# Group-norm multi-head attention followed by top-256 token attention, with residual adds

A Trainium2 kernel in Tile, and a series of changes to it. Each change is traced through the code, then its result is given.

`layer0` runs 64 units (8 batches, 4 head pairs, 2 query halves) as a software pipeline: the text `SLOT` gives the step order of one unit, and a suffix + or - takes a step from the next or the previous unit. Side work (projections, output projections, preparation of the next layer) passes through one PSUM bank of tag `g` in `fill`/`empty` pairs, at most five per unit. The end of `layer0` (`side`, `begin_layer1`, `finish`) also does the early steps of batch 0 for `layer1`: token rows, norms, value rows and rank counts. `layer1` ranks tokens by squared norm, gathers 256 of them, attends among them and writes the rows back. The TensorE, VectorE, ScalarE and GpSimd instructions keep code order through `manual_schedule(engines=ORDERED)`, while tile slots and generated semaphores order everything else.

## The inputs

The reference program's inputs, by name, type and shape:

~~~text
x: float32 [8, 512, 32, 32]
L0_conv_gn_w: float32 [512]
L0_conv_gn_b: float32 [512]
L0_conv_qkv_w: float32 [1536, 512]
L0_conv_qkv_b: float32 [1536]
L0_conv_proj_w: float32 [512, 512]
L0_conv_proj_b: float32 [512]
L1_conv_wq: float32 [512, 512]
L1_conv_wk: float32 [512, 512]
L1_conv_wv: float32 [512, 512]
L1_conv_wo: float32 [512, 512]
L1_conv_ln_w: float32 [512]
L1_conv_ln_b: float32 [512]
~~~

## The kernel

This version passes the check below.

~~~python
from contextlib import ExitStack
import concourse.bass as bass
import concourse.tile as tile
from concourse import mybir
from concourse.bass import ts
from concourse.masks import make_identity, make_lower_triangular
from concourse._compat import with_exitstack
F32 = mybir.dt.float32
BF16 = mybir.dt.bfloat16
AF = mybir.ActivationFunctionType
ALU = mybir.AluOpType
AX = mybir.AxisListType
PSUM = bass.MemoryType.PSUM
DRAM = bass.MemoryType.DRAM
P = 128
B = 8
C = 512
N = 1024
CT = C // P
NB = N // P
NH = 2
HALF = N // NH
HEADS = 8
HD = 64
NPAIR = HEADS // 2
GROUP = 16
TOP = 256
RT = TOP // P
GN_EPS = 1e-5
LN_EPS = 1e-5
QK_SCALE = HD ** -0.5
SEL_SCALE = C ** -0.5
CLIP = 80.0
XT = 4
ET = mybir.EngineType
ORDERED = {ET.PE, ET.DVE, ET.Activation, ET.Pool}
F32_MAX = 3.4028234663852886e38
SLOT = """
take- sc0+ sc1+ spread inv- empty0 keep1+ fill1 keep0+ sub1 sub0 val6- exp1 sc2+ max1+
exp0 sc3+ sub3 div- empty1 sub7 sub4 fill2 keep2+ max3+ exp3 val0 max2+ val1 exp7 exp4
add1 add3 keep3+ add4 sub5 val3 sc4+ sc5+ empty2 fill3 exp5 val7 add7 empty3 sub2 keep5+
val5 max4+ val4 max5+ sub6 fill4 keep4+ empty4 add5 exp2 sc6+ max6+ exp6 sc7+ add2 keep6+
max7+ add6 keep7+ fill0+ turn+ den neg+ val2
"""
BATCH = """
vkeep6- square1 inv-- put4 put2 holder- add3--- keep1 square2 back4--- att0-- att1-- who-
row6 put1 row0 add4--- row7 keep0 back7--- square0 row3 keep6 attk0-- put0 square3 vo0 row5
vput7- square6 getx- vput4- attk1-- keep3 square7 square5 add7--- vput5- back6--- keep7
finite vo1 attput-- add6--- vput0- vkeep0 keep5 spread1 spread0 selt1- fetch1-- imp1 imp0
count2 fetch0-- put6 selt0- count5 vo3 count7 vkeep1 selk1- selk0- qk1- count6 count3 qk0-
fetch5-- qk2- vput6- vput3- stats0- stats1- vput2- qk3- root0- stats2- root2- fetch2-- norm0-
vkeep3 put5 norm2- vput1- root1- vo4 vkeep4 stats3- fetch3-- norm1- vo2 root3- back0--
fetch6-- fetch4-- norm3- fetch7-- normt1- normt0- count4 vkeep2 add0-- put3 put7 back5--
normt2- normt3- scale2- scale3- row4+ add5-- back1-- scale1- count0 back2-- vo5 scale0-
count1 square4+ keep4+ place score0- score1- clip- back3-- vo6 vkeep5 pick0 add1-- exp- vo7
getv- add2-- pick1 row2+ probt- vkeep7 row1+ probk- keep2+
"""
END = """
vput7-- put2- keep1- add3---- square1- att0--- put1- holder-- inv--- who-- row0- vkeep6--
back4---- square2- row6- attk0--- row3- back7---- add7---- att1--- square0- back6----
add4---- row7- keep0- put4- square6- row5- keep6- keep7- attk1--- vo1- vo0- vput0-- put0-
getx-- square3- square5- add6---- keep3- attput--- square7- fetch1--- keep5- finite- selt1--
spread0- spread1- vkeep1- imp1- vput5-- imp0- put6- selt0-- fetch6--- count5- fetch5---
selk0-- fetch3--- selk1-- vo3- qk0-- count7- vkeep0- count6- count3- qk1-- fetch0--- put5-
qk2-- stats1-- stats0-- root1-- fetch2--- vkeep3- back0--- root0-- vo4- qk3-- stats2--
count2- fetch4--- root2-- norm0-- vput0- norm1-- vkeep4- put3- add0--- stats3-- root3--
normt0-- vo2- vput2-- norm2-- vput4-- vput6-- normt1-- row4 scale1-- norm3-- normt2--
normt3-- vput1-- vkeep2- scale2-- scale0-- square4 keep4 fetch7--- scale3-- count1- vo5-
count0- score1-- back5--- score0-- put7- add5--- clip-- vput3-- vo6- count4- place- vo7-
vkeep5- exp-- pick0- vkeep7- back3--- row1 probt-- vkeep6- back1--- inv-- add1--- probk--
row2 keep1 square2 square1 back2--- getv-- put1 back4--- att0-- add3--- add2--- vput1- keep2
row7 pick1- row0 row3 row6 put4 holder- keep0 square7 square3 back7--- put2 keep7 attk0--
add4--- who- add7--- att1-- row5 getx- square5 vo0 keep3 square0 attk1-- attput-- fetch5--
fetch4-- square6 put0 vput5- vo1 back6--- fetch1-- finite keep6 selt1- selt0- keep5 spread0
vkeep0 spread1 imp0 imp1 selk0- add6--- selk1- vo3 vput7- vput3- count2 vkeep1 fetch2--
count5 fetch0-- fetch3-- fetch7-- put5 count3 qk0- stats0- qk1- root0- count7 qk2- stats1-
norm0- count6 root1- qk3- put3 vkeep3 stats2- stats3- vo2 vo4 put6 root2- root3- back0--
norm3- norm2- norm1- fetch6-- vkeep2 count0 add0-- normt2- back5-- vput4- vput6- vkeep4
normt1- normt3- scale2- vput4 normt0- add5-- scale3- scale1- vo5 scale0- score1- put7 vput2-
count1 count4 place back1-- pick1 score0- back2-- vo6 vkeep5 clip- add2-- pick0 vo7 holder
exp- probt- add1-- vput0 vkeep6 getv- vkeep7 probk- back3-- back4-- who back6-- att1- att0-
inv- back7-- attk0- attk1- vput2 getx add3-- selt0 add4-- attput- selk0 add7-- fetch0-
fetch7- selt1 selk1 vput6 fetch3- qk0 stats0 add6-- qk2 fetch1- qk1 root0 fetch2- stats2
root2 norm2 stats1 root1 qk3 fetch6- norm0 back0- stats3 vput7 norm1 normt1 root3 vput3 norm3
fetch4- vput1 normt2 fetch5- scale2 vput5 back1- normt3 scale3 normt0 scale1 scale0 add0-
add1- getv score0 score1 clip back4- back5- back3- exp back6- probt probk att0 inv att1 attk0
attk1 add4- attput add6- back7- fetch2 fetch3 fetch0 add5- fetch1 fetch4 back2 fetch6 add3-
add2 back2- back6 fetch7 back4 fetch5 add2- add6 add7- back0 back3 add0 add4 add3 back5 add5
back1 back7 add7 add1
"""
def in_order(text):
    steps = []
    for word in text.split():
        name = word.rstrip("+-")
        ahead = word.count("+") - word.count("-")
        kind = name.rstrip("0123456789")
        steps.append((kind, ahead, int(name[len(kind):] or 0)))
    return steps
@with_exitstack
def attention_then_topk_attention(
    ctx: ExitStack,
    tc: tile.TileContext,
    x: bass.AP,
    gn_w: bass.AP,
    gn_b: bass.AP,
    qkv_wT: bass.AP,
    qkv_b: bass.AP,
    v_b: bass.AP,
    proj_wT: bass.AP,
    proj_b: bass.AP,
    wqT: bass.AP,
    wkT: bass.AP,
    wvT: bass.AP,
    woT: bass.AP,
    ln_w: bass.AP,
    ln_b: bass.AP,
    out: bass.AP,
):
    nc = tc.nc
    const = ctx.enter_context(tc.tile_pool(name="const", bufs=1))
    dram = ctx.enter_context(tc.tile_pool(name="dram", bufs=1, space=DRAM))
    x1_dram = [dram.tile([P, CT, N], F32, tag=f"x1d{b}", name=f"x1d{b}") for b in range(B)]
    ident = const.tile([P, P], F32, tag="ident", name="ident")
    make_identity(nc, ident)
    def vector_of(src, cols, name):
        t = const.tile([P, cols], F32, tag=name, name=name)
        nc.scalar.dma_start(t, src)
        return t
    def rsqrt(pool, v, cols, eps, name):
        ve = pool.tile([P, cols], F32, tag="rs_ve", name=f"rs_ve_{name}")
        nc.vector.tensor_scalar_add(ve, v, eps)
        y = pool.tile([P, cols], F32, tag="rs_y", name=f"rs_y_{name}")
        nc.scalar.activation(y, ve, AF.Sqrt)
        nc.vector.reciprocal(y, y)
        t = pool.tile([P, cols], F32, tag="rs_t", name=f"rs_t_{name}")
        nc.vector.tensor_mul(t, y, y)
        nc.vector.tensor_mul(t, t, ve)
        nc.vector.tensor_scalar(t, t, -0.5, 1.5, ALU.mult, ALU.add)
        r = pool.tile([P, cols], F32, tag="rs_r", name=f"rs_r_{name}")
        nc.vector.tensor_mul(r, y, t)
        return r
    xp = ctx.enter_context(tc.tile_pool(name="xp", bufs=1))
    wide = ctx.enter_context(tc.tile_pool(name="wide", bufs=1))
    keep_pool = ctx.enter_context(tc.tile_pool(name="r1", bufs=2))
    x_dram = [dram.tile([N, C], F32, tag=f"sx{b}", name=f"sx{b}") for b in range(B)]
    v_dram = [dram.tile([N, C], F32, tag=f"sv{b}", name=f"sv{b}") for b in range(B)]
    a_dram = [dram.tile([TOP, C], F32, tag=f"sa{b}", name=f"sa{b}") for b in range(B)]
    lw = vector_of(ln_w, CT, "lw")
    lb = vector_of(ln_b, CT, "lb")
    before = const.tile([P, P], F32, tag="before", name="before")
    iota_f = const.tile([P, TOP], F32, tag="iota_f", name="iota_f")
    token = const.tile([P, NB, 2], BF16, tag="token", name="token")
    def constants():
        make_lower_triangular(nc, before, val=1.0, diag=False)
        nc.gpsimd.iota(
            iota_f, pattern=[[1, TOP]], base=0, channel_multiplier=0,
            allow_small_or_imprecise_dtypes=True,
        )
        part = const.tile([P, 2, NB], F32, tag="part", name="part")
        nc.gpsimd.iota(
            part[:, 0, :], pattern=[[0, NB]], base=0, channel_multiplier=1,
            allow_small_or_imprecise_dtypes=True,
        )
        nc.gpsimd.iota(
            part[:, 1, :], pattern=[[P, NB]], base=0, channel_multiplier=0,
            allow_small_or_imprecise_dtypes=True,
        )
        nc.vector.tensor_copy(token, part.rearrange("p k a -> p a k"))
    def load_x1(b):
        if b % 2:
            t = pools["x2"].tile([P, CT, N], F32, tag="x2", name=f"x1_{b}")
        else:
            t = xp.tile([P, CT, N], F32, tag="x1", name=f"x1_{b}")
        for c in range(CT):
            nc.sync.dma_start(t[:, c, :], x1_dram[b][:, c, :])
        x1[b] = t
    def load_layer1():
        t = wide.tile([P, CT, 3 * C], F32, tag="w3", name="w1")
        for i, (name, src) in enumerate((("q", wqT), ("k", wkT), ("vo", None))):
            w[name] = t[:, :, ts(i, C)]
        load_x1(0)
        for name, src in (("q", wqT), ("k", wkT)):
            nc.sync.dma_start(w[name], src.rearrange("(k p) o -> p k o", p=P))
    tiles, pools, x1, w = {}, {"r1": keep_pool}, {}, {}
    def bank(key):
        if key not in tiles:
            tiles[key] = pools["g"].tile(
                [P, C], F32, tag="g", name="b_" + "_".join(map(str, key))
            )
        return tiles[key]
    def get(pool, key, shape, tag, bufs, dtype=F32):
        if key not in tiles:
            name = "_".join(map(str, key))
            tiles[key] = pools[pool].tile(shape, dtype, tag=tag, name=name, bufs=bufs)
        return tiles[key]
    def row(b, j):
        pt = bank(("pt", b, j))
        for c in range(CT):
            nc.tensor.transpose(pt[:, ts(c, P)], x1[b][:, c, ts(j, P)], ident)
    def square(b, j):
        norm = get("r1", ("norm", b), [P, NB], "norm", 2)
        sq = keep_pool.tile([P, C], F32, tag="sq", name=f"sq_{b}_{j}", bufs=1)
        nc.scalar.activation(sq, tiles["pt", b, j], AF.Square, accum_out=norm[:, j : j + 1])
    def keep_row(b, j):
        nc.scalar.copy(get("r1", ("xT", b, j), [P, C], "xT", XT), tiles["pt", b, j])
    def put(b, j):
        nc.scalar.dma_start(x_dram[b][ts(j, P), :], tiles["xT", b, j])
    def finite(b, _):
        norm = tiles["norm", b]
        fin = keep_pool.tile([P, NB], F32, tag="fin", name=f"fin_{b}")
        nc.vector.tensor_scalar(fin, norm, 0.0, F32_MAX, ALU.max, ALU.min)
        col = get("r1", ("col", b), [P, NB], "col", 2)
        nc.vector.scalar_tensor_tensor(col, norm, F32_MAX, fin, ALU.is_le, ALU.mult)
    def spread_row(b, j):
        pi = bank(("pi", b, j))
        for i in range(NB // 2):
            nb = j * (NB // 2) + i
            nc.tensor.transpose(
                pi[:, ts(i, P)], tiles["col", b][:, nb : nb + 1].broadcast_to([P, P]), ident
            )
    def imp(b, j):
        t = get("rp", ("imp", b), [P, N], "imp", 1)
        nc.scalar.copy(t[:, ts(j, HALF)], tiles["pi", b, j])
    def count(b, j):
        cnt = get("r1", ("count", b), [P, 3, NB], "count", 2)
        imps = tiles["imp", b]
        mine = tiles["col", b][:, j : j + 1]
        lo, hi = j * P, (j + 1) * P
        junk = tiles.get("junk")
        if junk is None:
            junk = pools["rp"].tile([P, N], F32, tag="junk", name=f"junk_{b}_{j}", bufs=1)
        if lo:
            nc.vector.tensor_scalar(
                junk[:, :lo], imps[:, :lo], mine, None, ALU.is_ge, ALU.add,
                accum_out=cnt[:, 0, j : j + 1],
            )
        else:
            nc.vector.memset(cnt[:, 0, 0:1], 0.0)
        nc.vector.tensor_scalar(
            junk[:, lo:], imps[:, lo:], mine, None, ALU.is_gt, ALU.add,
            accum_out=cnt[:, 1, j : j + 1],
        )
        nc.vector.scalar_tensor_tensor(
            junk[:, lo:hi], imps[:, lo:hi], mine, before, ALU.is_equal, ALU.mult,
            accum_out=cnt[:, 2, j : j + 1],
        )
    def vo(b, j):
        pv = bank(("pv", b, j))
        for k in range(CT):
            nc.tensor.matmul(
                pv, x1[b][:, k, ts(j, P)], w["vo"][:, k, :],
                start=(k == 0), stop=(k == CT - 1),
            )
    def vkeep(b, j):
        if ("V", b) not in tiles:
            if b % 3:
                tiles["V", b] = pools["up"].tile([P, NB, C], F32, tag=f"V{b % 3}", name=f"V_{b}")
            else:
                tiles["V", b] = xp.tile([P, CT, N], F32, tag="x0", name=f"V_{b}").rearrange(
                    "p c (a n) -> p (c a) n", n=C
                )
        V = tiles["V", b]
        nc.scalar.copy(V[:, j, :], tiles["pv", b, j])
    def vput(b, j):
        nc.scalar.dma_start(v_dram[b][ts(j, P), :], tiles["V", b][:, j, :])
    def place(b, _):
        cnt = tiles["count", b]
        t = get("rp", ("place", b), [P, NB], "place", 2)
        nc.vector.tensor_add(t, cnt[:, 0, :], cnt[:, 1, :])
        nc.vector.tensor_add(t, t, cnt[:, 2, :])
        nc.vector.tensor_copy(get("rp", ("at", b), [P, NB], "at", 4, mybir.dt.uint32), t)
    def pick(b, j):
        for i in range(NB // 2):
            nb = j * (NB // 2) + i
            t = get("rp", ("pick", b, nb), [P, TOP], "pick", NB, BF16)
            nc.vector.tensor_scalar(
                t, iota_f, tiles["place", b][:, nb : nb + 1], None, ALU.is_equal
            )
    def holder(b, _):
        pn = bank(("pn", b))
        for rb in range(RT):
            for nb in range(NB):
                nc.tensor.matmul(
                    pn[:, ts(rb, 2)], tiles["pick", b, nb][:, ts(rb, P)], token[:, nb, :],
                    start=(nb == 0), stop=(nb == NB - 1),
                )
    def who(b, _):
        f = pools["rp"].tile([P, RT], F32, tag="who", name=f"who_{b}")
        pn = tiles["pn", b][:, : 2 * RT].rearrange("p (r k) -> p r k", k=2)
        nc.vector.tensor_reduce(f, pn, AX.X, ALU.add)
        nc.vector.tensor_copy(get("rp", ("who", b), [P, RT], "holder", 2, mybir.dt.uint32), f)
    def gather(name, pool, src):
        def step(b, _):
            t = get(pool, (name, b), [P, RT, C], name, 2)
            for rb in range(RT):
                nc.gpsimd.indirect_dma_start(
                    t[:, rb, :], None, src[b][:, :],
                    bass.IndirectOffsetOnAxis(
                        ap=tiles["who", b][:, rb : rb + 1], axis=0
                    ),
                    bounds_check=N - 1, oob_is_err=False,
                )
        return step
    def selt(b, j):
        pt = bank(("st", b, j)).rearrange("p (a n) -> p a n", n=TOP)
        for a in range(2):
            for rb in range(RT):
                nc.tensor.transpose(
                    pt[:, a, ts(rb, P)], tiles["sel", b][:, rb, ts(2 * j + a, P)], ident
                )
    def selk(b, j):
        t = get("mp", ("selT", b), [P, CT, TOP], "selT", 1)
        nc.scalar.copy(
            t[:, 2 * j : 2 * j + 2, :],
            tiles["st", b, j].rearrange("p (a n) -> p a n", n=TOP),
        )
    def qk(b, i):
        which, rb = divmod(i, RT)
        pp = bank(("pp", b, i))
        for k in range(CT):
            nc.tensor.matmul(
                pp, tiles["selT", b][:, k, ts(rb, P)], w["qk"[which]][:, k, :],
                start=(k == 0), stop=(k == CT - 1),
            )
    def stats(b, i):
        bs = pools["mp"].tile([P, 6], F32, tag="bs", name=f"lbs_{b}_{i}", bufs=4)
        nc.vector.bn_stats(bs, tiles["pp", b, i])
        mv = get("mp", ("mv", b, i), [P, 2], "mv", 6)
        nc.vector.bn_aggr(mv, bs)
        nc.vector.tensor_scalar_add(
            get("mp", ("ve", b, i), [P, 1], "ve", 6), mv[:, 1:2], LN_EPS
        )
    def root(b, i):
        nc.scalar.activation(
            get("mp", ("sd", b, i), [P, 1], "sd", 6), tiles["ve", b, i], AF.Sqrt
        )
    def normal(b, i):
        which, rb = divmod(i, RT)
        ve, y = tiles["ve", b, i], tiles["sd", b, i]
        nc.vector.reciprocal(y, y)
        t = pools["mp"].tile([P, 1], F32, tag="nt", name=f"nt_{b}_{i}", bufs=4)
        nc.vector.tensor_mul(t, y, y)
        nc.vector.tensor_mul(t, t, ve)
        nc.vector.tensor_scalar(t, t, -0.5, 1.5, ALU.mult, ALU.add)
        nc.vector.tensor_mul(t, t, y)
        rows_ = get("mp", ("rows", b, which), [P, RT, C], "rows", 2)
        nc.vector.tensor_scalar(
            rows_[:, rb, :], tiles["pp", b, i], tiles["mv", b, i][:, 0:1], t,
            ALU.subtract, ALU.mult,
        )
    def normt(b, i):
        which, c2 = divmod(i, CT // 2)
        pt = bank(("nt", b, i)).rearrange("p (a n) -> p a n", n=TOP)
        for a in range(2):
            for rb in range(RT):
                nc.tensor.transpose(
                    pt[:, a, ts(rb, P)],
                    tiles["rows", b, which][:, rb, ts(2 * c2 + a, P)], ident,
                )
    def scale(b, i):
        which, c2 = divmod(i, CT // 2)
        pt = tiles["nt", b, i].rearrange("p (a n) -> p a n", n=TOP)
        t = get("mp", ("t", b, which), [P, CT, TOP], "t" + "qk"[which], 1)
        for a in range(2):
            c = 2 * c2 + a
            if which == 0:
                nc.scalar.activation(
                    t[:, c, :], pt[:, a, :], AF.Identity,
                    bias=lb[:, c : c + 1], scale=lw[:, c : c + 1],
                )
            else:
                nc.vector.tensor_scalar(
                    t[:, c, :], pt[:, a, :], lw[:, c : c + 1], lb[:, c : c + 1],
                    ALU.mult, ALU.add,
                )
    def score(b, rb):
        if ("sc", b) not in tiles:
            bank(("sc", b))
        psc = tiles["sc", b].rearrange("p (a n) -> p a n", n=TOP)
        for k in range(CT):
            nc.tensor.matmul(
                psc[:, rb, :], tiles["t", b, 0][:, k, ts(rb, P)], tiles["t", b, 1][:, k, :],
                start=(k == 0), stop=(k == CT - 1),
            )
    def clip(b, _):
        psc = tiles["sc", b].rearrange("p (a n) -> p a n", n=TOP)
        fin = pools["mp"].tile([P, RT, TOP], F32, tag="sfin", name=f"sfin_{b}", bufs=1)
        nc.vector.tensor_scalar(fin, psc, 0.0, 0.0, ALU.mult, ALU.is_equal)
        s = get("mp", ("s", b), [P, RT, TOP], "s", 1)
        nc.vector.tensor_scalar(s, psc, SEL_SCALE, CLIP, ALU.mult, ALU.min)
        nc.vector.scalar_tensor_tensor(s, s, -CLIP, fin, ALU.max, ALU.mult)
        nc.vector.tensor_reduce(
            get("mp", ("nm", b), [P, RT], "nm", 2), s, AX.X, ALU.max, negate=True
        )
    def exp(b, _):
        s, den = tiles["s", b], get("mp", ("den", b), [P, RT], "den", 2)
        for rb in range(RT):
            nc.scalar.activation(
                s[:, rb, :], s[:, rb, :], AF.Exp, bias=tiles["nm", b][:, rb : rb + 1],
                accum_out=den[:, rb : rb + 1],
            )
    def inv(b, _):
        nc.vector.reciprocal(tiles["den", b], tiles["den", b])
    def probt(b, _):
        pt = bank(("ppt", b)).rearrange("p (a n) -> p a n", n=TOP)
        for jb in range(RT):
            for rb in range(RT):
                nc.tensor.transpose(
                    pt[:, jb, ts(rb, P)], tiles["s", b][:, rb, ts(jb, P)], ident
                )
    def probk(b, _):
        nc.scalar.copy(
            get("mp", ("sT", b), [P, RT, TOP], "sT", 1),
            tiles["ppt", b].rearrange("p (a n) -> p a n", n=TOP),
        )
    def att(b, rb):
        pa = bank(("pa", b, rb))
        for jb in range(RT):
            nc.tensor.matmul(
                pa, tiles["sT", b][:, jb, ts(rb, P)], tiles["vs", b][:, jb, :],
                start=(jb == 0), stop=(jb == RT - 1),
            )
    def attk(b, rb):
        t = get("mp", ("att", b), [P, RT, C], "att", 1)
        nc.vector.tensor_scalar_mul(
            t[:, rb, :], tiles["pa", b, rb], tiles["den", b][:, rb : rb + 1]
        )
    def attput(b, _):
        nc.sync.dma_start(
            a_dram[b].rearrange("(r p) c -> p r c", p=P), tiles["att", b]
        )
    def fetch(b, j):
        nc.gpsimd.indirect_dma_start(
            tiles["V", b][:, j, :], None, a_dram[b][:, :],
            bass.IndirectOffsetOnAxis(ap=tiles["at", b][:, j : j + 1], axis=0),
            bounds_check=TOP - 1, oob_is_err=False,
        )
    def residual(b, i):
        ct, hf = divmod(i, NH)
        t = get("op", ("y", b, i), [P, HALF], "y", 6)
        nc.sync.dma_start(t, x1_dram[b][:, ct, ts(hf, HALF)])
    def back(b, i):
        ct, hf = divmod(i, NH)
        po = bank(("po", b, i))
        for j in range(HALF // P):
            nc.tensor.transpose(
                po[:, ts(j, P)],
                tiles["V", b][:, hf * (HALF // P) + j, ts(ct, P)], ident,
            )
    def add(b, i):
        ct, hf = divmod(i, NH)
        y = tiles["y", b, i]
        nc.vector.tensor_add(y, tiles["po", b, i], y)
        nc.sync.dma_start(out[b, ts(ct, P), ts(hf, HALF)], y)
    STEPS1 = {
        "row": row, "square": square, "keep": keep_row, "put": put, "finite": finite,
        "spread": spread_row, "imp": imp, "count": count, "vo": vo, "vkeep": vkeep,
        "vput": vput, "place": place, "pick": pick, "holder": holder, "who": who,
        "getx": gather("sel", "mp", x_dram), "getv": gather("vs", "mp", v_dram),
        "selt": selt, "selk": selk, "qk": qk, "stats": stats, "root": root,
        "norm": normal, "normt": normt, "scale": scale, "score": score, "clip": clip,
        "exp": exp, "inv": inv, "probt": probt, "probk": probk, "att": att,
        "attk": attk, "attput": attput, "fetch": fetch, "back": back, "add": add,
    }
    EARLY = {"row", "square", "keep", "put", "finite", "spread", "imp", "count", "vo", "vkeep", "vput"}
    def layer1():
        with ExitStack() as st:
            for name, bufs in (("x2", 1), ("rp", 2), ("up", 1), ("mp", 2), ("op", 3)):
                pools[name] = st.enter_context(tc.tile_pool(name=f"{name}_1", bufs=bufs))
            pools["g"] = st.enter_context(tc.tile_pool(name="ps_g1", bufs=8, space=PSUM))
            order = in_order(BATCH)
            steps = []
            for t in range(-1, B - 2):
                if 0 <= t:
                    steps.append(("load", t + 1, 0))
                steps += [
                    (name, t + ahead, i) for name, ahead, i in order
                    if 0 <= t + ahead and (t + ahead or name not in EARLY)
                ]
            steps.append(("load", B - 1, 0))
            steps += [(name, B - 1 + ahead, i) for name, ahead, i in in_order(END)]
            loads = iter([(b, i) for name, b, i in steps if name == "add"])
            with tc.manual_schedule(engines=ORDERED):
                for _ in range(4):
                    residual(*next(loads))
                for name, b, i in steps:
                    if name == "load":
                        load_x1(b)
                        continue
                    STEPS1[name](b, i)
                    if name == "add":
                        for one in [next(loads, None)]:
                            if one:
                                residual(*one)
    def layer0():
        with ExitStack() as st:
            qp = st.enter_context(tc.tile_pool(name="qp", bufs=2))
            wpool = st.enter_context(tc.tile_pool(name="w0", bufs=1))
            vp = st.enter_context(tc.tile_pool(name="vp", bufs=2))
            op = st.enter_context(tc.tile_pool(name="op0", bufs=NPAIR + 2))
            ep = st.enter_context(tc.tile_pool(name="ep", bufs=14))
            mp = st.enter_context(tc.tile_pool(name="mp0", bufs=1))
            ap = st.enter_context(tc.tile_pool(name="ap", bufs=2))
            rp = st.enter_context(tc.tile_pool(name="rp0", bufs=2))
            sp = st.enter_context(tc.tile_pool(name="sp", bufs=2))
            ps_m = st.enter_context(tc.tile_pool(name="ps_m", bufs=1, space=PSUM))
            ps_s = st.enter_context(tc.tile_pool(name="ps_s", bufs=2, space=PSUM))
            ps_a = st.enter_context(tc.tile_pool(name="ps_a", bufs=1, space=PSUM))
            ps_g = st.enter_context(tc.tile_pool(name="ps_g", bufs=1, space=PSUM))
            def load_x(b):
                t = xp.tile([P, CT, N], F32, tag=f"x{b % 2}", name=f"x_{b}")
                for c in range(CT):
                    nc.sync.dma_start(t[:, c, :], x[b, ts(c, P), :])
                return t
            hs = {0: load_x(0)}
            gw = vector_of(gn_w, CT, "gw")
            gb = vector_of(gn_b, CT, "gb")
            wqkv = wide.tile([P, CT, 3 * C], F32, tag="w3", name="wqkv")
            wsrc = qkv_wT.rearrange("(k p) o -> p k o", p=P)
            for part in range(3):
                nc.sync.dma_start(wqkv[:, :, ts(part, C)], wsrc[:, :, ts(part, C)])
            bqkv = vector_of(qkv_b, 3 * CT, "bqkv")
            wp = wpool.tile([P, CT, C], F32, tag="wp", name="wp")
            nc.sync.dma_start(wp, proj_wT.rearrange("(k p) o -> p k o", p=P))
            bp = vector_of(proj_b, CT, "bp")
            gmat = wpool.tile([P, P], F32, tag="gmat", name="gmat")
            g3 = gmat.rearrange("p (g j) -> p g j", j=GROUP)
            nc.gpsimd.memset(gmat, 1.0 / GROUP)
            nc.gpsimd.affine_select(
                out=g3, in_=g3, compare_op=ALU.is_ge, fill=0.0, base=0,
                pattern=[[-GROUP, P // GROUP], [0, GROUP]], channel_multiplier=1,
            )
            nc.gpsimd.affine_select(
                out=g3, in_=g3, compare_op=ALU.is_ge, fill=0.0, base=GROUP - 1,
                pattern=[[GROUP, P // GROUP], [0, GROUP]], channel_multiplier=-1,
            )
            ones0 = wpool.tile([P, P], F32, tag="ones0", name="ones0")
            nc.gpsimd.memset(ones0, 1.0)
            vs, qs, ks, os = {}, {}, {}, {}
            raw, high, sums, avs, dens, gns, groups, resid = {}, {}, {}, {}, {}, {}, {}, {}
            def norm_stats(b, c):
                if c == 0:
                    gns[b] = sp.tile([P, CT, 2], F32, tag="mv", name=f"mv_{b}")
                bs = sp.tile([P, NH, 6], F32, tag="bs", name=f"bs_{b}_{c}")
                for hf in range(NH):
                    nc.vector.bn_stats(bs[:, hf, :], hs[b][:, c, ts(hf, HALF)])
                nc.vector.bn_aggr(gns[b][:, c, :], bs)
            def norm_mean(b):
                mv = gns[b]
                pm = ps_g.tile([P, HALF], F32, tag="g", name=f"pm_{b}")
                nc.tensor.matmul(pm[:, :CT], gmat, mv[:, :, 0], start=True, stop=True)
                gm = sp.tile([P, CT], F32, tag="gm", name=f"gm_{b}")
                nc.vector.tensor_copy(gm, pm[:, :CT])
                d = sp.tile([P, CT], F32, tag="gd", name=f"gd_{b}")
                nc.vector.tensor_sub(d, mv[:, :, 0], gm)
                nc.vector.tensor_mul(d, d, d)
                nc.vector.tensor_add(d, d, mv[:, :, 1])
                gns[b] = gm, d
            def norm_apply(b):
                xt = hs[b]
                gm, d = gns.pop(b)
                pv = ps_g.tile([P, HALF], F32, tag="g", name=f"pv_{b}")
                nc.tensor.matmul(pv[:, :CT], gmat, d, start=True, stop=True)
                rstd = rsqrt(sp, pv[:, :CT], CT, GN_EPS, f"gn{b}")
                sc = sp.tile([P, CT], F32, tag="gsc", name=f"gsc_{b}")
                nc.vector.tensor_mul(sc, rstd, gw)
                sh = sp.tile([P, CT], F32, tag="gsh", name=f"gsh_{b}")
                nc.vector.tensor_mul(sh, gm, sc)
                nc.vector.tensor_sub(sh, gb, sh)
                for c in range(CT):
                    nc.vector.tensor_scalar(
                        xt[:, c, :], xt[:, c, :], sc[:, c : c + 1], sh[:, c : c + 1],
                        ALU.mult, ALU.add,
                    )
            def project(p, which, hf):
                b, hp = divmod(p, NPAIR)
                all_ = (qs, ks)[which]
                ot = which * CT + hp
                def fill(pq):
                    for k in range(CT):
                        nc.tensor.matmul(
                            pq, wqkv[:, k, ts(ot, P)], hs[b][:, k, ts(hf, HALF)],
                            start=(k == 0), stop=(k == CT - 1),
                        )
                def empty(pq):
                    if hf == 0:
                        all_[p] = qp.tile([P, N], F32, tag="qk"[which], name=f"{'qk'[which]}_{p}")
                    nc.scalar.activation(
                        all_[p][:, ts(hf, HALF)], pq, AF.Identity, bias=bqkv[:, ot : ot + 1],
                    )
                return fill, empty
            def v_tokens(m, part):
                b, hm = divmod(m, NPAIR // 2)
                def fill(pv):
                    for j in range(2):
                        for k in range(CT):
                            nc.tensor.matmul(
                                pv[:, ts(j, 2 * P)], hs[b][:, k, ts(2 * part + j, P)],
                                wqkv[:, k, 2 * C + hm * 2 * P : 2 * C + (hm + 1) * 2 * P],
                                start=(k == 0), stop=(k == CT - 1),
                            )
                def empty(pv):
                    if part == 0:
                        vs[m] = vp.tile([P, NB, 2 * P], F32, tag="v", name=f"v_{m}")
                    nc.scalar.copy(
                        vs[m][:, ts(part, 2), :], pv.rearrange("p (a c) -> p a c", c=2 * P)
                    )
                return fill, empty
            def project_out(b, mt, hf):
                def fill(po):
                    for k in range(CT):
                        nc.tensor.matmul(
                            po, wp[:, k, ts(mt, P)], os[b * NPAIR + k][:, ts(hf, HALF)],
                            start=(k == 0), stop=(k == CT - 1),
                        )
                def empty(po):
                    xr = resid.pop((b, mt, hf))
                    nc.vector.scalar_tensor_tensor(
                        xr, po, pb[:, mt : mt + 1], xr, ALU.add, ALU.add,
                    )
                    nc.sync.dma_start(x1_dram[b][:, mt, ts(hf, HALF)], xr)
                return fill, empty
            def load_residual(b, mt, hf):
                xr = rp.tile([P, HALF], F32, tag="xr", name=f"xr_{b}_{mt}_{hf}")
                nc.sync.dma_start(xr, x[b, ts(mt, P), ts(hf, HALF)])
                resid[b, mt, hf] = xr
            pb = wpool.tile([P, CT], F32, tag="pb", name="pb")
            def bias_out(mt):
                def fill(pt):
                    for k in range(CT):
                        nc.tensor.matmul(
                            pt[:, :1], wp[:, k, ts(mt, P)],
                            bqkv[:, 2 * CT + k : 2 * CT + k + 1],
                            start=(k == 0), stop=(k == CT - 1),
                        )
                def empty(pt):
                    nc.vector.tensor_add(pb[:, mt : mt + 1], pt[:, :1], bp[:, mt : mt + 1])
                return fill, empty
            PAIRS = B * NPAIR
            UNITS = PAIRS * NH
            def side(t):
                todo = []
                p, hf = divmod(t, NH)
                b, at = divmod(t, NPAIR * NH)
                m, part = divmod(t, 2 * NH)
                if hf == 0 and p + 1 < PAIRS:
                    todo += [project(p + 1, 1, h) for h in range(NH)]
                if hf == 1 and p + 2 < PAIRS:
                    todo += [project(p + 2, 0, h) for h in range(NH)]
                if m + 1 < PAIRS // 2:
                    todo.append(v_tokens(m + 1, part))
                if 1 <= at <= CT:
                    if b:
                        todo += [project_out(b - 1, at - 1, h) for h in range(NH)]
                    else:
                        todo.append(bias_out(at - 1))
                if t == UNITS - 3:
                    todo += [turned_values(mt) for mt in range(CT)] + [joint(0)]
                if t == UNITS - 2:
                    todo += [joint(c) for c in range(1, CT)] + [token_rows(j) for j in range(2)]
                if t == UNITS - 1:
                    todo += [token_rows(j) for j in range(2, 7)]
                return todo
            def turned_values(mt):
                def fill(pt):
                    for c in range(CT):
                        nc.tensor.transpose(pt[:, ts(c, P)], pair[:, c, ts(mt, P)], ident)
                def empty(pt):
                    if mt == 0:
                        tiles["wvn"] = vp.tile([P, NB, 2 * P], F32, tag="v", name="wvn").rearrange(
                            "p (m a) c -> p m (a c)", m=CT
                        )
                    nc.scalar.copy(tiles["wvn"][:, mt, :], pt)
                pair = tiles["pair"]
                return fill, empty
            def joint(c):
                def fill(pt):
                    for mt in range(CT):
                        nc.tensor.matmul(
                            pt, tiles["wvn"][:, mt, ts(c, P)], tiles["pair"][:, mt, C:],
                            start=(mt == 0), stop=(mt == CT - 1),
                        )
                def empty(pt):
                    nc.scalar.copy(w["vo"][:, c, :], pt)
                return fill, empty
            def token_rows(j):
                def fill(pt):
                    tiles["pt", 0, j] = pt
                    row(0, j)
                def empty(pt):
                    square(0, j)
                    keep_row(0, j)
                    put(0, j)
                return fill, empty
            def token_values(j):
                def fill(pv):
                    tiles["pv", 0, j] = pv
                    vo(0, j)
                def empty(pv):
                    vkeep(0, j)
                    vput(0, j)
                return fill, empty
            sides, banks = {}, {}
            def fill(t, i):
                if t not in sides:
                    sides[t] = side(t)
                if i < len(sides[t]):
                    banks[t, i] = ps_g.tile([P, HALF], F32, tag="g", name=f"g_{t}_{i}")
                    sides[t][i][0](banks[t, i])
            def empty(t, i):
                if (t, i) in banks:
                    sides[t][i][1](banks.pop((t, i)))
            def scores(t, j):
                p, hf = divmod(t, NH)
                sc = ps_s.tile([P, 2, HALF], F32, tag="s", name=f"sc_{t}_{j}")
                for hh in range(2):
                    r = slice(HD * hh, HD * hh + HD)
                    nc.tensor.matmul(
                        sc[:, hh, :], ks[p][r, ts(j, P)], qs[p][r, ts(hf, HALF)],
                        start=True, stop=True,
                    )
                banks["s", t, j] = sc
                raw[t, j] = ep.tile([P, 2, HALF], F32, tag="e", name=f"e_{t}_{j}")
            def keep(t, j):
                nc.scalar.copy(raw[t, j], banks["s", t, j])
            def highest(t, j):
                if j == 1:
                    high[t] = mp.tile([P, 2, HALF], F32, tag="high", name=f"high_{t}")
                nc.vector.tensor_tensor(
                    high[t], banks["s", t, j], raw[t, 0] if j == 1 else high[t], ALU.max
                )
            def turn(t, _):
                m = high.pop(t).rearrange("p a n -> p (a n)")
                pt = ps_s.tile([P, 2 * HALF // P, P], F32, tag="s", name=f"pt_{t}")
                for i in range(2 * HALF // P):
                    nc.tensor.transpose(pt[:, i, :], m[:, ts(i, P)], ident)
                banks["t", t] = pt
            def negate(t, _):
                nm = sp.tile([P, 2 * HALF // P], F32, tag="nm", name=f"nm_{t}")
                nc.vector.tensor_reduce(nm, banks.pop(("t", t)), AX.X, ALU.max, negate=True)
                high[t] = nm
            def spread(t, _):
                nm = high.pop(t)
                ns = ps_m.tile([P, 2, HALF], F32, tag="m", name=f"ns_{t}")
                flat = ns.rearrange("p a n -> p (a n)")
                for i in range(2 * HALF // P):
                    nc.tensor.transpose(
                        flat[:, ts(i, P)], nm[:, i : i + 1].broadcast_to([P, P]), ident
                    )
                high[t] = ns
            def shift(t, j):
                nc.vector.tensor_tensor(raw[t, j], raw[t, j], high[t], ALU.add)
            def exponential(t, j):
                nc.scalar.activation(raw[t, j], raw[t, j], AF.Exp, scale=QK_SCALE)
            def add(t, j):
                if j == 1:
                    sums[t] = ap.tile([P, 2, HALF], F32, tag="es", name=f"es_{t}", bufs=1)
                nc.gpsimd.tensor_add(sums[t], raw[t, 0] if j == 1 else sums[t], raw[t, j])
            def values(t, j):
                p, hf = divmod(t, NH)
                if j == FIRST:
                    avs[t] = ps_a.tile([P, HALF], F32, tag="av", name=f"av_{t}")
                e = raw[t, j]
                for hh in range(2):
                    nc.tensor.matmul(
                        avs[t][HD * hh : HD * hh + HD, :],
                        vs[p // 2][:, j, (p % 2) * P + HD * hh : (p % 2) * P + HD * hh + HD],
                        e[:, hh, :], start=(j == FIRST), stop=(j == LAST),
                    )
            def total(t, _):
                den = ps_s.tile([P, 2, HALF], F32, tag="s", name=f"den_{t}")
                es = sums.pop(t)
                for hh in range(2):
                    nc.tensor.matmul(
                        den[HD * hh : HD * hh + HD, 0, :], ones0[:, :HD], es[:, hh, :],
                        start=True, stop=True,
                    )
                dens[t] = den
            def take(t, _):
                ri = ap.tile([P, HALF], F32, tag="ri", name=f"ri_{t}")
                nc.scalar.copy(ri, dens[t][:, 0, :])
                dens[t] = ri
            def invert(t, _):
                nc.vector.reciprocal(dens[t], dens[t])
            def divide(t, _):
                p, hf = divmod(t, NH)
                if hf == 0:
                    os[p] = op.tile([P, N], F32, tag="o", name=f"o_{p}")
                nc.vector.tensor_mul(os[p][:, ts(hf, HALF)], avs.pop(t), dens.pop(t))
            STEPS = {
                "sc": scores, "keep": keep, "max": highest, "turn": turn, "neg": negate,
                "spread": spread, "sub": shift, "exp": exponential, "add": add, "val": values,
                "den": total, "take": take, "inv": invert, "div": divide,
                "fill": fill, "empty": empty,
            }
            order = in_order(SLOT)
            by_age = sorted(
                (-ahead, i, j) for i, (name, ahead, j) in enumerate(order) if name == "val"
            )
            FIRST, LAST = by_age[0][2], by_age[-1][2]
            last = []
            def also(step):
                if len(last) % 3 == 2:
                    pt = ps_g.tile([P, HALF], F32, tag="g", name=f"last_{len(last)}")
                else:
                    pt = ps_s.tile([P, 2, HALF], F32, tag="s", name=f"last_{len(last)}")[:, 0, :]
                step[0](pt)
                last.append((step[1], pt))
                if len(last) > 1:
                    last[-2][0](last[-2][1])
            def importance(j):
                def fill(pi):
                    tiles["pi", 0, j] = pi
                    spread_row(0, j)
                return fill, lambda pi: imp(0, j)
            def spare(name):
                return ep.tile([P, 2, HALF], F32, tag="e", name=name).rearrange("p a n -> p (a n)")
            def count_first(j):
                tiles["junk"] = spare(f"junk_{j}")
                count(0, j)
                del tiles["junk"]
            def begin_layer1():
                also(token_rows(7))
                also(token_values(0))
                finite(0, 0)
                also(token_values(1))
                tiles["imp", 0] = spare("imp_0")
                also(importance(0))
                also(importance(1))
                also(token_values(2))
                count_first(0)
                count_first(1)
                total(UNITS - 1, 0)
            def finish():
                outs = [(mt, hf) for hf in range(NH) for mt in range(CT)]
                for i, one in enumerate(outs):
                    load_residual(B - 1, *one)
                    also(project_out(B - 1, *one))
                    if i < 5:
                        also(token_values(3 + i))
                    if i < 6:
                        count_first(2 + i)
                last[-1][0](last[-1][1])
            with tc.manual_schedule(engines=ORDERED):
                for c in range(CT):
                    norm_stats(0, c)
                norm_mean(0)
                norm_apply(0)
                first = [project(0, which, hf) for which in (1, 0) for hf in range(NH)]
                first += [v_tokens(0, part) for part in range(2 * NH)]
                first += [project(1, 0, hf) for hf in range(NH)]
                for i, (begin, end) in enumerate(first):
                    pt = ps_g.tile([P, HALF], F32, tag="g", name=f"first_{i}")
                    begin(pt)
                    end(pt)
                for t in range(-1, UNITS + 1):
                    b, at = divmod(t, NPAIR * NH)
                    norm = 0 <= t and b + 1 < B
                    if norm and at == 0:
                        hs[b + 1] = load_x(b + 1)
                    if b == B - 1 and at == 0:
                        pair = tiles["pair"] = xp.tile([P, CT, N], F32, tag="x0", name="pair")
                        for i, src in enumerate((wvT, woT)):
                            nc.sync.dma_start(
                                pair[:, :, ts(i, C)], src.rearrange("(k p) o -> p k o", p=P)
                            )
                    if t == 2:
                        constants()
                    if t == UNITS - 3:
                        load_layer1()
                    if 0 < b < B and 1 <= at <= CT:
                        for hf in range(NH):
                            load_residual(b - 1, at - 1, hf)
                    for name, ahead, j in order:
                        if 0 <= t + ahead < UNITS and (name, t) != ("den", UNITS - 1):
                            STEPS[name](t + ahead, j)
                        if norm and name == "div" and at < CT:
                            norm_stats(b + 1, at)
                        if norm and at == CT - 1 and (name, j) == ("empty", 1):
                            norm_mean(b + 1)
                        if norm and at == CT - 1 and (name, j) == ("empty", 3):
                            norm_apply(b + 1)
                    if t == UNITS - 1:
                        begin_layer1()
                finish()
    layer0()
    layer1()
def kernel(**inputs):
    import numpy as _np
    import concourse.bacc as _bacc
    import concourse.tile as _tile
    from concourse import mybir as _mybir
    from concourse.bass_utils import run_bass_kernel_spmd as _run
    def whole(a):
        return _np.ascontiguousarray(a)
    def columns(a):
        return whole(_np.reshape(a, (-1, P)).T)
    i = {name: _np.asarray(a) for name, a in inputs.items()}
    laid = {
        "x": whole(i["x"]).reshape(B, C, N),
        "gn_w": columns(i["L0_conv_gn_w"]),
        "gn_b": columns(i["L0_conv_gn_b"]),
        "qkv_wT": whole(i["L0_conv_qkv_w"].T),
        "qkv_b": columns(i["L0_conv_qkv_b"]),
        "v_b": whole(i["L0_conv_qkv_b"][2 * C :]).reshape(1, C),
        "proj_wT": whole(i["L0_conv_proj_w"].T),
        "proj_b": columns(i["L0_conv_proj_b"]),
        "wqT": whole(i["L1_conv_wq"].T),
        "wkT": whole(i["L1_conv_wk"].T),
        "wvT": whole(i["L1_conv_wv"].T),
        "woT": whole(i["L1_conv_wo"].T),
        "ln_w": columns(i["L1_conv_ln_w"]),
        "ln_b": columns(i["L1_conv_ln_b"]),
    }
    nc = _bacc.Bacc("TRN2", target_bir_lowering=False, num_devices=1)
    arrays, args = {}, []
    for name, a in laid.items():
        arrays[f"in_{name}_dram"] = a
        args.append(
            nc.dram_tensor(f"in_{name}_dram", a.shape, _mybir.dt.from_np(a.dtype), kind="ExternalInput").ap()
        )
    args.append(nc.dram_tensor("out_0_dram", (B, C, N), F32, kind="ExternalOutput").ap())
    with _tile.TileContext(nc) as tc:
        attention_then_topk_attention(tc, *args)
    r = _run(nc, [arrays], core_ids=[0])
    return r.results[0]["out_0_dram"].reshape(B, C, 32, 32)
~~~

## The check

Each version is built for the chip and then run in the instruction-level simulator with its race detector on. The run must end, and the outputs must be finite and agree with the reference within bounds. A version can fail by a data race (a PSUM bank conflict among them), a semaphore race, a deadlock, NaN or inf, wrong values, a read of memory that it has not written, or a refusal by the build. The simulator fills memory that was never written with NaN and refuses most reads of bytes that still belong to an earlier tile. Tile gives a tile its slot at its first write; tiles of one tag take their slots in the order in which the code first writes them, while other ready work may be reordered; a deadlock over slots is found when the kernel is built.

## Change 1, to the kernel above

~~~diff
--- before.py
+++ after.py
@@ -620,8 +620,9 @@
                     )
                     nc.sync.dma_start(x1_dram[b][:, mt, ts(hf, HALF)], xr)
                 return fill, empty
-            def load_residual(b, mt, hf):
-                xr = rp.tile([P, HALF], F32, tag="xr", name=f"xr_{b}_{mt}_{hf}")
+            def load_residual(b, mt, hf, xr=None):
+                if xr is None:
+                    xr = rp.tile([P, HALF], F32, tag="xr", name=f"xr_{b}_{mt}_{hf}")
                 nc.sync.dma_start(xr, x[b, ts(mt, P), ts(hf, HALF)])
                 resid[b, mt, hf] = xr
             pb = wpool.tile([P, CT], F32, tag="pb", name="pb")
@@ -654,13 +655,22 @@
                         todo += [project_out(b - 1, at - 1, h) for h in range(NH)]
                     else:
                         todo.append(bias_out(at - 1))
+                if t == UNITS - 4:
+                    held.append(todo.pop())
+                    todo += [turned_values(0), turned_values(1)]
                 if t == UNITS - 3:
-                    todo += [turned_values(mt) for mt in range(CT)] + [joint(0)]
+                    todo += [
+                        held.pop(), turned_values(2), turned_values(3), joint(0), joint(1),
+                    ]
                 if t == UNITS - 2:
-                    todo += [joint(c) for c in range(1, CT)] + [token_rows(j) for j in range(2)]
+                    todo += [
+                        joint(2), joint(3), token_values(0), token_rows(0), token_values(1),
+                    ]
                 if t == UNITS - 1:
-                    todo += [token_rows(j) for j in range(2, 7)]
+                    todo += [token_values(2), token_rows(1)]
+                    todo += [project_out(B - 1, mt, 0) for mt in range(3)]
                 return todo
+            held = []
             def turned_values(mt):
                 def fill(pt):
                     for c in range(CT):
@@ -819,27 +829,32 @@
                 tiles["junk"] = spare(f"junk_{j}")
                 count(0, j)
                 del tiles["junk"]
+            outs = [(CT - 1, 0)] + [(mt, 1) for mt in range(CT)]
             def begin_layer1():
-                also(token_rows(7))
-                also(token_values(0))
+                for one in outs[:2]:
+                    load_residual(B - 1, *one)
+                for one in (
+                    token_rows(2), token_rows(3), token_values(3), token_rows(4), token_rows(5),
+                    token_values(4), token_rows(6), token_rows(7), token_values(5),
+                ):
+                    also(one)
                 finite(0, 0)
-                also(token_values(1))
                 tiles["imp", 0] = spare("imp_0")
                 also(importance(0))
                 also(importance(1))
-                also(token_values(2))
-                count_first(0)
-                count_first(1)
+                also(token_values(6))
+                for j in range(4):
+                    count_first(j)
                 total(UNITS - 1, 0)
             def finish():
-                outs = [(mt, hf) for hf in range(NH) for mt in range(CT)]
                 for i, one in enumerate(outs):
-                    load_residual(B - 1, *one)
+                    if i > 1:
+                        load_residual(B - 1, *one, spare(f"xr_last_{3 + i}")[:, :HALF])
                     also(project_out(B - 1, *one))
-                    if i < 5:
-                        also(token_values(3 + i))
-                    if i < 6:
-                        count_first(2 + i)
+                    if i == 0:
+                        also(token_values(7))
+                    if i < 4:
+                        count_first(4 + i)
                 last[-1][0](last[-1][1])
             with tc.manual_schedule(engines=ORDERED):
                 for c in range(CT):
@@ -871,6 +886,9 @@
                     if 0 < b < B and 1 <= at <= CT:
                         for hf in range(NH):
                             load_residual(b - 1, at - 1, hf)
+                    if t == UNITS - 1:
+                        for mt in range(3):
+                            load_residual(B - 1, mt, 0, spare(f"xr_last_{mt}")[:, :HALF])
                     for name, ahead, j in order:
                         if 0 <= t + ahead < UNITS and (name, t) != ("den", UNITS - 1):
                             STEPS[name](t + ahead, j)
~~~

The change spreads the end-of-layer work differently: turned_values, joint, token_values and three project_out(B - 1, mt, 0) steps move into earlier units, and most of the last residuals are loaded into spare tiles. Two things are to be checked: whether each moved project_out reads os only after divide has written that half, and whether the ep slots serve the xr_last, imp_0 and junk tiles without a circular wait.

`side` for unit 63 puts `project_out(B - 1, mt, 0)` at indices 2 to 4, so the matmuls go out with `fill2` to `fill4` of slot 63. They read half 0 of `os[28]` to `os[31]`. The youngest such half is unit 62, divided by `div-` in slot 63, and `SLOT` has `div-` ahead of `fill2`. The other five outputs run in `finish`, behind slot 64, whose `div-` writes half 1 of `os[31]`. The held step of batch 6 fills at the end of slot 60, before `os[30]` takes the slot of `os[24]` in slot 61. Every read follows its write.

Tag `e` has 14 slots. When `xr_last_0` to `xr_last_2` are loaded, unit 63 holds eight and `raw[62, 6]` one, 12 in all. Slot 63 finishes seven tiles of unit 63, and `empty2` to `empty4` store the three residuals. After that `imp_0` and `raw[63, 6]` stay, each junk tile ends with its own count, and the last three residuals end with their stores. No release depends on a step queued behind a waiting tile, so no circle forms.

Verdict: it passes the check.

Result: the version passed the check.

## Change 2, on top of change 1

~~~diff
--- before.py
+++ after.py
@@ -843,7 +843,7 @@
                 also(importance(0))
                 also(importance(1))
                 also(token_values(6))
-                for j in range(4):
+                for j in range(3):
                     count_first(j)
                 total(UNITS - 1, 0)
             def finish():
@@ -852,6 +852,7 @@
                         load_residual(B - 1, *one, spare(f"xr_last_{3 + i}")[:, :HALF])
                     also(project_out(B - 1, *one))
                     if i == 0:
+                        count_first(3)
                         also(token_values(7))
                     if i < 4:
                         count_first(4 + i)
~~~

The change takes count_first(3) out of begin_layer1 and runs it in finish, after the first project_out there and before token_values(7). Two things are to be checked: whether all eight columns of the count tile are written, with imp_0 still held, before place(0) reads them, and whether the new place of junk_3 among the ep tiles and of its Vector instructions leaves no circular wait with the pending project_out.

`begin_layer1` counts columns 0, 1 and 2; `finish` counts 3 and 4 at i = 0, then 5, 6 and 7 at i = 1, 2 and 3. Each `count(0, j)` writes column j of all three planes, with `memset` standing in for plane 0 at j = 0. `imp_0` is complete once `also(token_values(6))` empties `importance(1)`, ahead of every count, and it keeps its slot until its last reader, `count(0, 7)`. `place(0)` is issued in `layer1`, after `finish`, so it finds eight written columns.

At `count_first(3)` the step `project_out(B - 1, 3, 0)` is filled but not emptied; its `scalar_tensor_tensor` is issued from `also(token_values(7))`, behind the count on VectorE. The count reads `imp_0`, `col` and `before`, none of which comes from that step. Of the 14 `e` slots, `imp_0` is the only long-lived holder, since slot 64's `val6-` was the last reader of `raw[63, 6]`. `take-` of slot 64 has freed the bank pair of `den_63`, so `token_values(7)` gets a `ps_s` slot beside the pending one. Count, then addition, both proceed.

Verdict: it passes the check.

Result: the version passed the check.

## Change 3, on top of change 1

~~~diff
--- before.py
+++ after.py
@@ -842,7 +842,7 @@
                 tiles["imp", 0] = spare("imp_0")
                 also(importance(0))
                 also(importance(1))
-                also(token_values(6))
+                also(token_values(4))
                 for j in range(4):
                     count_first(j)
                 total(UNITS - 1, 0)
~~~

The change replaces the token_values(6) call near the end of begin_layer1 with token_values(4). Two things are to be checked: whether vkeep and vput write all eight token blocks of V_0 and v_dram[0] before getv gathers from them, and whether every write to block 4 of V_0 is ordered against the vput DMAs that read that block.

For batch 0 only `token_values` calls `vo`, `vkeep` and `vput`, because `layer1` leaves out the kinds in `EARLY` when `t + ahead` is 0. Its arguments are 0 and 1 in unit 62, 2 in unit 63, 3, 4 and 5 in the loop of `begin_layer1`, 4 again near its end, and 7 in `finish`. That is eight calls for seven blocks. Block 6 has none, so nothing has written `V_0[:, 6, :]` or rows 768 to 895 of `v_dram[0]` when `getv(0)` runs.

Block 4 is copied twice. The second copy waits for the first `vput` to have read the block and stores the same products, so that place holds.

`token_rows` covers all eight blocks, so tokens 768 to 895 compete for the 256 places. For each one chosen, `getv` moves an unwritten row of `v_dram[0]`, NaN, into `vs`. For each one not chosen, `fetch` skips the out-of-range index and `back` transposes the unwritten row of `V_0`. `getv` meets the fault first, because `fetch` needs `attput`, which is computed from `vs`.

Verdict: it produces NaN or inf.

Result: the version produced NaN or inf.

~~~text
NonfiniteError: sv0_90 has 7680 nan elements, 11.71875% of the runs that the gather moves
~~~

## Change 4, on top of change 1

~~~diff
--- before.py
+++ after.py
@@ -847,12 +847,12 @@
                     count_first(j)
                 total(UNITS - 1, 0)
             def finish():
+                outs = [(mt, 0) for mt in (2, 3)] + [(mt, 1) for mt in range(CT)]
                 for i, one in enumerate(outs):
-                    if i > 1:
-                        load_residual(B - 1, *one, spare(f"xr_last_{3 + i}")[:, :HALF])
+                    load_residual(B - 1, *one)
                     also(project_out(B - 1, *one))
-                    if i == 0:
-                        also(token_values(7))
+                    if i < 3:
+                        also(token_values(5 + i))
                     if i < 4:
                         count_first(4 + i)
                 last[-1][0](last[-1][1])
~~~

The change gives finish its own list of six project_out steps, loads each residual into an rp tile, and runs token_values(5) to (7) there. Two things are to be checked: whether the rp slots, two of them filled by begin_layer1, come free for each xr tile, and whether side, begin_layer1 and finish together leave every block of x1_dram[B - 1], V_0 and v_dram[0] written with correct values.

`begin_layer1` fills both `rp` slots with residuals (3, 0) and (0, 1). `finish` loads those keys again at i = 1 and 2, before `resid.pop` takes them, so the first two tiles have only their load as access and free their slots when it lands. Loads 0 and 1 take these. Load 2 needs step 0, emptied by `also(token_values(5))`; loads 3 and 4 need steps 1 and 2, emptied by the calls for blocks 6 and 7; load 5 needs step 3, emptied when step 4 is filled. Each emptying precedes the load that waits for it.

`side` writes (0, 0), (1, 0) and (2, 0) of `x1_dram[B - 1]`; `finish` writes (2, 0) again, (3, 0) and the four blocks of half 1. The second (2, 0) starts from `x`, so it stores the same sum. `token_values` runs 0, 1 and 2 in `side`, 3 to 6 in `begin_layer1`, and 5, 6, 7 in `finish`. The repeated copies into `V_0` wait for the earlier `vput` reads and carry equal values. Counts 0 to 3 and 4 to 7 are also complete.

Verdict: it passes the check.

Result: the version passed the check.

## Change 5, on top of change 1

~~~diff
--- before.py
+++ after.py
@@ -655,22 +655,13 @@
                         todo += [project_out(b - 1, at - 1, h) for h in range(NH)]
                     else:
                         todo.append(bias_out(at - 1))
-                if t == UNITS - 4:
-                    held.append(todo.pop())
-                    todo += [turned_values(0), turned_values(1)]
                 if t == UNITS - 3:
-                    todo += [
-                        held.pop(), turned_values(2), turned_values(3), joint(0), joint(1),
-                    ]
+                    todo += [turned_values(mt) for mt in range(CT)] + [joint(0)]
                 if t == UNITS - 2:
-                    todo += [
-                        joint(2), joint(3), token_values(0), token_rows(0), token_values(1),
-                    ]
+                    todo += [joint(c) for c in range(1, CT)] + [token_rows(j) for j in range(2)]
                 if t == UNITS - 1:
-                    todo += [token_values(2), token_rows(1)]
-                    todo += [project_out(B - 1, mt, 0) for mt in range(3)]
+                    todo += [token_rows(j) for j in range(2, 7)]
                 return todo
-            held = []
             def turned_values(mt):
                 def fill(pt):
                     for c in range(CT):
~~~

The change puts the step lists that side returns for the last units back to their earlier form and removes held, while begin_layer1 and finish stay as they are. Two things are to be checked: whether project_out writes all eight blocks of x1_dram[B - 1] before load_x1 reads them, and whether token_values writes all eight blocks of V_0 and v_dram[0] before getv reads v_dram[0].

`finish` runs `project_out` for (3, 0) and the four blocks of half 1, and `side` now has none for batch 7. Three blocks of `x1_dram[B - 1]` stay unwritten.

`token_values` is called with 3 to 7 only, so blocks 0, 1 and 2 of `V_0` and `v_dram[0]` are missing too. Both faults need a run to show. A slot deadlock is found while the kernel is built, so it is met first.

`token_rows(2)` to `token_rows(6)` now occur in unit 63 and again in `begin_layer1`. `get` returns the existing tile for a known key, so `xT` tiles 2 to 5 live until their second `put`. They fill all `XT = 4` slots by `empty3`. At `empty4`, `keep_row(0, 6)` needs a fifth. The first release needs the second copy into tile 2, which stands behind that copy on ScalarE: each waits for the other. `exp2` of unit 63 is queued behind that copy too, TensorE stalls at `val2`, `x1_0` and `x1_1` keep readers, and `load_x1(2)` and `load_x1(3)` wait for tags `x1` and `x2`.

Verdict: it deadlocks.

Result: the version deadlocked.

~~~text
DeadlockException: Deadlock detected!
Tile x1_2_10483 (needed by I-10484, InstDMACopy from kernel.py::175) is waiting for a slot of tag 'x1' of pool 'xp' (bufs=1); all of that tag's slots are held by x1_0_9782.
Tile x1_3_10874 (needed by I-10875, InstDMACopy from kernel.py::175) is waiting for a slot of tag 'x2' of pool 'x2_1' (bufs=1); all of that tag's slots are held by x1_1_10435.
Tile xT_0_6_10188 (needed by I-10189, InstTensorCopy from kernel.py::205) is waiting for a slot of tag 'xT' of pool 'r1' (bufs=4); all of that tag's slots are held by xT_0_2_10112, xT_0_3_10131, xT_0_4_10158, xT_0_5_10172.
If the tiles on a line above must be live at the same time, raise bufs= for their tag or give some of them another tag.
  line 932, in kernel: with _tile.TileContext(nc) as tc:
~~~
